# A change to a kernel

A Trainium2 kernel in raw Bass. Each change is traced through the code before it is run; then its result is given, and at the end why.

## The inputs

From the reference program:

~~~python
kernel_name = 'mk_decoder_preln_d2_seqx_r8_5553f2'
~~~

The reference program's inputs, by name, type and shape:

~~~text
x: float32 [16, 128, 128]
ctx_768: float32 [16, 128, 96]
L0_attn_w_qkv: float32 [128, 384]
L0_attn_w_out: float32 [128, 128]
L0_attn_b_out: float32 [128]
L0_xattn_Wq: float32 [128, 128]
L0_xattn_bq: float32 [128]
L0_xattn_Wk: float32 [96, 128]
L0_xattn_bk: float32 [128]
L0_xattn_Wv: float32 [96, 128]
L0_xattn_bv: float32 [128]
L0_xattn_Wo: float32 [128, 128]
L0_xattn_bo: float32 [128]
L0_ffn_Wg: float32 [128, 8]
L0_ffn_bg: float32 [8]
L0_ffn_W1: float32 [8, 128, 512]
L0_ffn_b1: float32 [8, 512]
L0_ffn_W2: float32 [8, 512, 128]
L0_ffn_b2: float32 [8, 128]
L1_attn_Wq: float32 [128, 1024]
L1_attn_Wkv: float32 [128, 2048]
L1_attn_Wo: float32 [1024, 128]
L1_xattn_Wv: float32 [64, 128]
L1_xattn_bv: float32 [64]
L1_xattn_Wt: float32 [64, 96]
L1_xattn_bt: float32 [64]
L1_ffn_w_gate: float32 [352, 128]
L1_ffn_w_up: float32 [352, 128]
L1_ffn_w_down: float32 [128, 352]
~~~

## The kernel

This version passes the check below. Parts that the changes do not touch are left out, as marked.

~~~python
from contextlib import ExitStack
import concourse.bass as bass
from concourse import mybir
F32 = mybir.dt.float32
F32R = mybir.dt.float32r
BF16 = mybir.dt.bfloat16
ALU = mybir.AluOpType
ACT = mybir.ActivationFunctionType
AX = mybir.AxisListType
B = 16
S = 128
D = 128
C = 96
E = 8
H = 16
HD = D // H
NG = 4
# ... lines 18 to 21 left out
def wait(eng, sem, t, per=1, plus=0):
    value = per * t + plus
    if isinstance(value, int) and value <= 0:
        return
    eng.wait_ge(sem, value)
# ... lines 27 to 35 left out
def valid(t, count):
    return not isinstance(t, int) or 0 <= t < count
def loop_staged(eng, count, step, ahead=2, behind=1):
    last = count - 1 - ahead
    start = behind if behind % 2 else behind + 1
    stop = start + (last - start + 1) // 2 * 2
    for t in range(-ahead, start):
        step(t, t % 2)
    with eng.Fori(start, stop - 1, 2) as t:
        step(t, start % 2)
        step(t + 1, (start + 1) % 2)
    for t in range(stop, count + behind):
        step(t, t % 2)
# ... lines 49 to 54 left out
def give_back(nc, *stages):
    nc.all_engine_barrier()
    nc.clear_and_free_semaphores([x for s in stages for x in s.values()])
    nc.all_engine_barrier()
def load_block(nc, M, d):
    with ExitStack() as ctx:
        s = semaphores(nc, "load", "x consts cleared stats aggr mv")
        with nc.Block() as block:
            @block.sync
            def _(sp):
                for q in range(4):
                    sp.dma_start(M.x[:, 4 * q:4 * q + 4, :],
                                 d["x"][4 * q:4 * q + 4].rearrange("b p d -> p b d")).then_inc(s["x"], 16)
                sp.wait_ge(s["x"], 64)
            @block.scalar
            def _(act):
                act.dma_start(M.ident[:, :], d["ident"]).then_inc(s["consts"], 16)
                act.dma_start(M.signs[:, :], d["signs"]).then_inc(s["consts"], 16)
                act.wait_ge(s["consts"], 32)
            @block.gpsimd
            def _(pool):
                nc.gpsimd.memset(M.ones[:, :], 1.0).then_inc(s["cleared"], 1)
                nc.gpsimd.memset(M.head_ones[:, :], 0.0).then_inc(s["cleared"], 1)
                for p in range(2):
                    nc.gpsimd.memset(M.kxx[p][:, :, :, :].bitcast(F32), 0.0).then_inc(s["cleared"], 1)
                    nc.gpsimd.memset(M.qxx[p][:, :, :, :].bitcast(F32), 0.0).then_inc(s["cleared"], 1)
                    nc.gpsimd.memset(M.v_exp[p][:, :, :], 0.0).then_inc(s["cleared"], 1)
                pool.wait_ge(s["cleared"], 8)
                nc.gpsimd.memset(diagonal(M.head_ones[:, :].rearrange("p (g c) -> p g c", g=1)), 1.0).then_inc(s["cleared"], 1)
                pool.wait_ge(s["cleared"], 9)
            @block.vector
            def _(dve):
                dve.wait_ge(s["x"], 64)
                with dve.Fori(0, B) as t:
                    wait(dve, s["aggr"], t)
                    nc.vector.bn_stats(M.stats[:, :], M.x[:, t, :]).then_inc(s["stats"], 1)
                    wait(dve, s["stats"], t, plus=1)
                    rest(dve, M)
                    nc.vector.bn_aggr(M.mv1[:, :], M.stats[:, :]).then_inc(s["aggr"], 1)
                    wait(dve, s["aggr"], t, plus=1)
                    nc.vector.tensor_copy(M.mv[:, t, :], M.mv1[:, :]).then_inc(s["mv"], 1)
                dve.wait_ge(s["mv"], B)
def scales_block(nc, M, tag):
    with ExitStack() as ctx:
        s = semaphores(nc, tag, "var root done")
        with nc.Block() as block:
            @block.vector
            def _(dve):
                nc.vector.tensor_scalar(M.rstd[:, :, 0], M.mv[:, :, 1], EPS_LN, None, ALU.add).then_inc(s["var"], 1)
                dve.wait_ge(s["root"], 1)
                nc.vector.reciprocal(M.rstd[:, :, 0], M.root[:, :]).then_inc(s["done"], 1)
                dve.wait_ge(s["done"], 1)
            @block.scalar
            def _(act):
                act.wait_ge(s["var"], 1)
                nc.scalar.activation(M.root[:, :], M.rstd[:, :, 0], ACT.Sqrt).then_inc(s["root"], 1)
def layer0_attention(nc, M, d, tag, cross):
# ... lines 112 to 118 stand in the diff
        wk = sb("wk", [KC, NG, 128])
        wv = sb("wv", [KC, D])
        wo = sb("wo", [D, D])
        bo = sb("bo", [1, D])
        bq = sb("bq", [1, NG, 128])
        xn, xt = sb("xn", [S, D]), sb("xt", [D, S])
        cb, ct = sb("cb", [S, C]), sb("ct", [C + 1, S])
        q_hi, k_hi = sb("q_hi", [128, NG, S], F32R), sb("k_hi", [128, NG, S], F32R)
        qx = [sb(f"qx{p}", [128, NG, S], F32R) for p in range(2)]
        kx = [sb(f"kx{p}", [128, NG, S], F32R) for p in range(2)]
        row = [sb(f"row{p}", [128, H * S], F32R) for p in range(2)]
        side = sb("side", [128, S], F32R)
        sidef = sb("sidef", [128, S])
        upper = sb("upper", [128, NG * S], BF16)
# ... lines 133 to 135 left out
        mt = sb("mt", [H, S], F32R)
        mt_lo = sb("mt_lo", [H, S], F32R)
        lt, lt_hi, lt_lo = sb("lt", [H, S]), sb("lt_hi", [H, S], F32R), sb("lt_lo", [H, S], F32R)
        probs = [sb(f"probs{p}", [S, NG, NG * S]) for p in range(2)]
        rden, on = sb("rden", [128, S]), sb("on", [128, S])
        kxx, qxx, v_exp, ones, x, ident = M.kxx, M.qxx, M.v_exp, M.ones, M.x, M.ident
        floor = M.floor
# ... lines 143 to 148 stand in the diff
            def _(sp):
                sp.dma_start(wq[:, :, :], d[tag + "_wq"]).then_inc(s["weights"], 16)
                sp.dma_start(wk[:, :, :], d[tag + "_wk"]).then_inc(s["weights"], 16)
                sp.dma_start(wv[:, :], d[tag + "_wv"]).then_inc(s["weights"], 16)
                sp.dma_start(wo[:, :], d[tag + "_wo"]).then_inc(s["weights"], 16)
                sp.dma_start(bo[:, :], d[tag + "_bo"]).then_inc(s["weights"], 16)
                if cross:
                    sp.dma_start(bq[:, :, :], d[tag + "_bq"]).then_inc(s["weights"], 16)
                    sp.dma_start(sidef[:, :], d["two_rows"]).then_inc(s["weights"], 16)
                else:
                    sp.dma_start(sidef[:, :], d["causal_side"]).then_inc(s["weights"], 16)
                    sp.dma_start(upperf[:, :], d["causal_upper"]).then_inc(s["weights"], 16)
# ... lines 161 to 171 stand in the diff
                        r = slice(32 * j, 32 * j + 32)
                        sp.dma_start(kxx[p][r, :, j, :].bitcast(F32), kx[p][r, :, :].bitcast(F32)).then_inc(s["kxx"], 16)
                def spread_rows(t, p):
                    wait(sp, s["mt"], t, plus=1)
                    sp.dma_start(row[p][ROW:ROW + 1, :].bitcast(F32), mt[:, :].bitcast(F32)).then_inc(s["row"], 16)
                    if cross:
                        wait(sp, s["mt_lo"], t, plus=1)
                        sp.dma_start(row[p][1:2, :].bitcast(F32), mt_lo[:, :].bitcast(F32)).then_inc(s["row"], 16)
                        wait(sp, s["lt_lo"], t, plus=1)
                        sp.dma_start(floor[p][0:1, :].bitcast(F32), lt_hi[:, :].bitcast(F32)).then_inc(s["lrow"], 16)
                        sp.dma_start(floor[p][1:2, :].bitcast(F32), lt_lo[:, :].bitcast(F32)).then_inc(s["lrow"], 16)
                sp.wait_ge(s["masks"], MASKS)
                if cross:
                    load_context(0)
                def step(t, p):
# ... lines 187 to 203 stand in the diff
                        nc.tensor.transpose(misc[0:C, 0:S], cb[:, :], ident[:, :]).then_inc(s["ct_ps"], 1)
                def queries(t):
                    wait(pe, s["xt"], t, plus=1)
                    wait(pe, s["kx"], t)
                    for g in range(NG):
                        o = qk_bank[:, g * S:(g + 1) * S]
                        mm = nc.tensor.matmul(o, wq[:, g, :], xt[:, :], start=True, stop=not cross)
# ... lines 211 to 223 stand in the diff
                    mm.then_inc(s["k_ps"], 1)
                def maxima(t, p, g):
                    if g == 0:
                        wait(pe, s["kxx"], t, per=64, plus=64)
                    wait(pe, s["maxed"], t, per=NG, plus=g - 1)
                    o = smax_bank[g % 2]
                    mm = nc.tensor.matmul(o[:, :], qx[p][:, g, :], kxx[p][:, g, :, :], start=True, stop=cross)
                    if not cross:
# ... lines 232 to 241 stand in the diff
                        wait(pe, s["maxed"], t, per=NG, plus=NG)
                    nc.tensor.transpose(misc[0:H, 0:S], m[:, :], ident[:, :]).then_inc(s["mt_ps"], 1)
                def scores(t, p, g):
                    if g == 0:
                        wait(pe, s["qxx"], t, per=64, plus=64)
                        wait(pe, s["row"], t, per=32 if cross else 16, plus=32 if cross else 16)
                        if cross:
                            wait(pe, s["lrow"], t, per=32, plus=32)
                    wait(pe, s["probs"], t, per=NG, plus=g - 1)
                    o = st_bank[g % 2]
                    nc.tensor.matmul(o[:, :], kx[p][:, g, :], qxx[p][:, g, :, :], start=True, stop=False)
                    nc.tensor.matmul(o[:, :], side[:, :], row[p][:, g * 512:(g + 1) * 512],
                                     start=False, stop=True).then_inc(s["st_ps"], 1)
                    if cross:
# ... lines 256 to 309 stand in the diff
                        nc.scalar.activation(ct[0:C, :], misc[0:C, 0:S], ACT.Copy).then_inc(s["ct"], 1)
                def high_queries(t):
                    wait(act, s["q_ps"], t, plus=1)
                    wait(act, s["qx"], t)
                    nc.scalar.activation(q_hi[:, :, :], qk_bank[:, :], ACT.Copy).then_inc(s["q_hi"], 1)
                def high_keys(t):
                    wait(act, s["k_ps"], t, plus=1)
                    wait(act, s["kx"], t)
                    nc.scalar.activation(k_hi[:, :, :], qk_bank[:, :], ACT.Copy).then_inc(s["k_hi"], 1)
                def exps(t, p, g):
                    wait(act, s["pv"], t, plus=-1)
                    wait(act, s["st_ps"], t, per=NG, plus=g + 1)
                    nc.scalar.activation(probs[p][:, g, :], st_bank[g % 2][:, :], ACT.Exp, scale=SCALE0).then_inc(s["probs"], 1)
                def turn_maxima(t):
                    wait(act, s["mt_ps"], t, plus=1)
                    wait(act, s["row"], t, per=32 if cross else 16)
                    nc.scalar.activation(mt[:, :], misc[0:H, 0:S], ACT.Copy).then_inc(s["mt"], 1)
                    if cross:
                        wait(act, s["lt_lo"], t)
                        nc.scalar.activation(lt[:, :], misc[0:H, 0:S], ACT.Exp, bias=M.minus_clamp[0:H, :],
                                             scale=SCALE0).then_inc(s["lt"], 1)
                        wait(act, s["lt"], t, plus=1)
# ... lines 332 to 345 stand in the diff
                    if valid(t, B):
# ... lines 347 to 352 stand in the diff
                grouped = lambda b: b[:, :].rearrange("p (g s) -> p g s", g=NG)
                def normalise(t):
                    wait(dve, s["xt_ps"], t)
                    nc.vector.tensor_scalar(xn[:, :], x[:, t, :], M.mv[:, t, 0:1], M.rstd[:, t, :],
                                            ALU.subtract, ALU.mult).then_inc(s["xn"], 1)
# ... lines 358 to 374 stand in the diff
                    mx = m_raw if cross else m
                    if g == 0:
                        wait(dve, s["m_clip" if cross else "mt_ps"], t)
                    wait(dve, s["smax_ps"], t, per=NG, plus=g + 1)
                    nc.vector.tensor_reduce(mx[:, 4 * g:4 * g + 4], smax_bank[g % 2][:, :].rearrange("p (j k) -> p j k", j=4),
                                            AX.X, ALU.max, negate=True).then_inc(s["maxed"], 1)
                    if cross and g == NG - 1:
                        wait(dve, s["maxed"], t, per=NG, plus=NG)
                        wait(dve, s["mt_ps"], t)
                        nc.vector.tensor_scalar(m[:, :], m_raw[:, :], CLAMP / SCALE0, -CLAMP / SCALE0,
                                                ALU.min, ALU.max).then_inc(s["m_clip"], 1)
                def turn_maxima(t):
                    wait(dve, s["lt"], t, plus=1)
                    wait(dve, s["row"], t, per=32)
                    nc.vector.tensor_tensor(mt_lo[:, :], misc[0:H, 0:S], mt[:, :].bitcast(F32), ALU.subtract).then_inc(s["mt_lo"], 1)
                    wait(dve, s["lt_hi"], t, plus=1)
                    wait(dve, s["lrow"], t, per=32)
                    nc.vector.tensor_tensor(lt_lo[:, :], lt[:, :], lt_hi[:, :].bitcast(F32), ALU.subtract).then_inc(s["lt_lo"], 1)
                def clip(t, p, g):
                    wait(dve, s["probs"], t, per=NG, plus=g + 1)
                    wait(dve, s["l_ps"], t, per=NG, plus=g + 1)
                    nc.vector.scalar_tensor_tensor(probs[p][:, g, :], probs[p][:, g, :], 1.0, l_bank[:, :],
                                                   ALU.min, ALU.max).then_inc(s["clipped"], 1)
                def finish(t):
                    wait(dve, s["pv"], t, plus=1)
                    nc.vector.reciprocal(rden[:, :], pv_bank[:, S:2 * S]).then_inc(s["rden"], 1)
                    wait(dve, s["rden"], t, plus=1)
                    wait(dve, s["y_ps"], t)
                    nc.vector.tensor_tensor(on[:, :], pv_bank[:, 0:S], rden[:, :], ALU.mult).then_inc(s["o_norm"], 1)
                def residual(t):
                    wait(dve, s["y_ps"], t, plus=1)
                    nc.vector.tensor_tensor(x[:, t, :], x[:, t, :], misc[:, 0:D], ALU.add).then_inc(s["x_done"], 1)
                    wait(dve, s["x_done"], t, plus=1)
                    row_statistics(nc, M, dve, s, t)
# ... lines 409 to 411 left out
                for p in range(2):
                    if cross:
                        nc.vector.memset(row[p][:, :].bitcast(F32), 0.0).then_inc(s["masks"], 1)
                        nc.vector.memset(floor[p][:, :].bitcast(F32), 0.0).then_inc(s["masks"], 1)
                    else:
                        nc.vector.tensor_scalar(row[p][:, :].rearrange("p (h q) -> p h q", h=H),
                                                ident[:, :].rearrange("p (a q) -> p a q", a=1).broadcast_to([S, H, S]),
                                                -BIG, None, ALU.mult).then_inc(s["masks"], 1)
                if cross:
                    nc.vector.memset(ct[C:C + 1, :], 1.0).then_inc(s["masks"], 1)
                    nc.vector.memset(M.minus_clamp[:, :], -CLAMP).then_inc(s["masks"], 1)
                else:
                    nc.vector.tensor_scalar(upper[:, :].rearrange("p (j k) -> p j k", j=4),
                                            upperf[:, :].rearrange("p (a k) -> p a k", a=1).broadcast_to([S, 4, S]),
# ... lines 426 to 449 stand in the diff
                        expand_values(t + 2, p)
                    if valid(t + 3, B):
                        normalise(t + 3)
                loop_staged(dve, B, step)
                dve.wait_ge(s["mv"], B)
    M.mv, M.mv_next = M.mv_next, M.mv
# ... lines 456 to 459 left out
def gate_block(nc, M, d):
    with ExitStack() as ctx:
        sb = lambda n, shape, dt=F32: ctx.enter_context(nc.sbuf_tensor(f"gate_{n}", shape, dt))
        s = semaphores(nc, "gate", """load w2 xn xt_ps xt hi lo logit_ps logits step exps sel_ps selt b2_ps x_done
            w_hi w_lo""")
        wg, bg, b2, falling = sb("wg", [D, E]), sb("bg", [1, E]), sb("b2", [E, D]), sb("falling", [S, E])
        xn, xt = [sb(f"xn{j}", [S, D]) for j in range(4)], sb("xt", [D, 4 * S])
# ... lines 467 to 472 left out
        with nc.Block() as block:
            @block.sync
            def _(sp):
                for n, t in (("gate_wg", wg), ("gate_bg", bg), ("gate_b2", b2), ("falling", falling)):
                    sp.dma_start(t[:, :], d[n]).then_inc(s["load"], 16)
                sp.dma_start(M.w1[:, :, :], d["w1"]).then_inc(s["w2"], 16)
                sp.dma_start(M.w2[:, :, :, :], d["w2"]).then_inc(s["w2"], 16)
                sp.dma_start(M.b1[:, :, :], d["b1"]).then_inc(s["w2"], 16)
                sp.wait_ge(s["w2"], 48)
            @block.gpsimd
            def _(pool):
                pass
            @block.tensor
            def _(pe):
                pe.wait_ge(s["load"], 64)
                with pe.Fori(0, NB) as q:
                    wait(pe, s["hi"], q)
                    wait(pe, s["lo"], q)
                    for j in range(4):
                        wait(pe, s["xn"], q, per=4, plus=j + 1)
                        nc.tensor.transpose(turn[:, j * S:(j + 1) * S], xn[j][:, :], M.ident[:, :]).then_inc(s["xt_ps"], 1)
                    wait(pe, s["xt"], q, plus=1)
                    wait(pe, s["logits"], q)
                    for j in range(4):
                        o = logit_bank[:, j * E:(j + 1) * E]
                        nc.tensor.matmul(o, xt[:, j * S:(j + 1) * S], wg[:, :], start=True, stop=False)
                        mm = nc.tensor.matmul(o, M.ones[0:1, 0:S], bg[:, :], start=False, stop=True)
                    mm.then_inc(s["logit_ps"], 1)
                pe.wait_ge(s["step"], 19)
                with pe.Fori(0, NB) as q:
                    wait(pe, s["x_done"], q, per=4)
                    wait(pe, s["selt"], q)
                    for j in range(4):
                        wait(pe, s["xn"], q, per=4, plus=4 * NB + j + 1)
                        nc.tensor.transpose(selt_bank[0:E, j * S:(j + 1) * S], xn[j][:, 0:E], M.ident[:, :]).then_inc(s["sel_ps"], 1)
                    wait(pe, s["selt"], q, plus=1)
                    for j in range(4):
                        mm = nc.tensor.matmul(b2_bank[:, j * S:(j + 1) * S], selt[:, j * S:(j + 1) * S], b2[:, :], start=True, stop=True)
                    mm.then_inc(s["b2_ps"], 1)
            @block.scalar
            def _(act):
                with act.Fori(0, NB) as q:
                    wait(act, s["xt_ps"], q, per=4, plus=4)
                    wait(act, s["logit_ps"], q)
                    nc.scalar.activation(xt[:, :], turn[:, :], ACT.Copy).then_inc(s["xt"], 1)
                    nc.scalar.activation(M.xt_hi[:, q, :], turn[:, :], ACT.Copy).then_inc(s["hi"], 1)
# ... lines 519 to 521 left out
                nc.scalar.activation(M.w1_hi[:, :, :], M.w1[:, :, :], ACT.Copy).then_inc(s["w_hi"], 1)
                with act.Fori(0, NB) as q:
                    wait(act, s["sel_ps"], q, per=4, plus=4)
                    wait(act, s["b2_ps"], q)
                    nc.scalar.activation(selt[:, :], selt_bank[0:E, :], ACT.Copy).then_inc(s["selt"], 1)
            @block.vector
            def _(dve):
                with dve.Fori(0, NB) as q:
                    wait(dve, s["xt_ps"], q, per=4)
                    for j in range(4):
                        nc.vector.tensor_scalar(xn[j][:, :], M.x[:, 4 * q + j, :], M.mv[:, 4 * q + j, 0:1],
                                                M.rstd[:, 4 * q + j, :], ALU.subtract, ALU.mult).then_inc(s["xn"], 1)
# ... lines 534 to 574 left out
                dve.wait_ge(s["xt_ps"], 4 * NB)
                with dve.Fori(0, NB) as q:
                    for j in range(4):
                        wait(dve, s["sel_ps"], q, per=4, plus=0)
                        V.tensor_copy(xn[j][:, 0:E], M.sel[:, 4 * q + j, :]).then_inc(s["xn"], 1)
                    wait(dve, s["b2_ps"], q, plus=1)
                    for j in range(4):
                        V.tensor_tensor(M.x[:, 4 * q + j, :], M.x[:, 4 * q + j, :], b2_bank[:, j * S:(j + 1) * S], ALU.add).then_inc(s["x_done"], 1)
                dve.wait_ge(s["x_done"], B)
                dve.wait_ge(s["w_lo"], 1)
def expert_block(nc, M, d):
    with ExitStack() as ctx:
        sb = lambda n, shape, dt=F32: ctx.enter_context(nc.sbuf_tensor(f"experts_{n}", shape, dt))
        s = semaphores(nc, "experts", "up h down x_done stats aggr mv")
# ... lines 589 to 591 left out
        with nc.Block() as block:
            @block.tensor
            def _(pe):
                def up(q, e):
                    for c in range(4):
                        wait(pe, s["h"], q, per=4 * E, plus=4 * e + c - 3)
                        o, w = up_bank[c], slice(c * 128, (c + 1) * 128)
# ... lines 599 to 601 left out
                def down(q, e):
                    wait(pe, s["h"], q, per=4 * E, plus=4 * e + 4)
                    wait(pe, s["x_done"], q, per=4 * E, plus=4 * e - 4)
                    for j in range(4):
                        for c in range(4):
                            mm = nc.tensor.matmul(down_bank[e % 2][:, j * S:(j + 1) * S], h[e % 2][:, c, j * S:(j + 1) * S],
                                                  M.w2[:, e, c, :], start=(c == 0), stop=(c == 3))
                    mm.then_inc(s["down"], 1)
# ... lines 610 to 636 left out
            def _(dve):
                def take(q, e):
                    wait(dve, s["down"], q, per=E, plus=e + 1)
                    for j in range(4):
                        if e > 0:
                            wait(dve, s["x_done"], q, per=4 * E, plus=4 * e + j - 3)
                        nc.vector.scalar_tensor_tensor(M.x[:, 4 * q + j, :], down_bank[e % 2][:, j * S:(j + 1) * S],
                                                       M.sel[:, 4 * q + j, e:e + 1], M.x[:, 4 * q + j, :],
                                                       ALU.mult, ALU.add).then_inc(s["x_done"], 1)
                with dve.Fori(0, NB) as q:
                    for e in range(E):
                        take(q, e)
                    for j in range(4):
                        wait(dve, s["x_done"], q, per=4 * E, plus=4 * E)
                        row_statistics(nc, M, dve, s, 4 * q + j)
                dve.wait_ge(s["mv"], B)
    M.mv, M.mv_next = M.mv_next, M.mv
def turn_block(nc, M, tag, write):
    with ExitStack() as ctx:
        s = semaphores(nc, tag, "xn xt_ps out")
        xn = [ctx.enter_context(nc.sbuf_tensor(f"{tag}_xn{p}", [S, D], F32)) for p in range(2)]
        with nc.Block() as block:
            @block.vector
            def _(dve):
                def pair(t0):
                    for p in range(2):
                        t = t0 + p
                        wait(dve, s["xt_ps"], t0, plus=p - 1)
                        nc.vector.tensor_scalar(xn[p][:, :], M.x[:, t, :], M.mv[:, t, 0:1], M.rstd[:, t, :],
                                                ALU.subtract, ALU.mult).then_inc(s["xn"], 1)
                pairs(dve, B, pair)
            @block.tensor
            def _(pe):
                def pair(t0):
                    for p in range(2):
                        wait(pe, s["xn"], t0, plus=p + 1)
                        wait(pe, s["out"], t0, plus=p - 1)
                        nc.tensor.transpose(M.bank[p][:, 0:S], xn[p][:, :], M.ident[:, :]).then_inc(s["xt_ps"], 1)
                pairs(pe, B, pair)
            @block.scalar
            def _(act):
                def pair(t0):
                    for p in range(2):
                        wait(act, s["xt_ps"], t0, plus=p + 1)
                        nc.scalar.activation(write(t0 + p), M.bank[p][:, 0:S], ACT.Copy).then_inc(s["out"], 1)
                pairs(act, B, pair)
def batch_attention(nc, M, d):
    with ExitStack() as ctx:
# ... lines 685 to 687 left out
        PAIR, HB = H // 2, 64
# ... lines 689 to 695 left out
        row = [sb(f"row{p}", [128, H * S], F32R) for p in range(2)]
# ... lines 697 to 699 left out
        m, mt = sb("m", [S, H]), sb("mt", [H, S], F32R)
        probs = sb("probs", [S, H, S])
        rden, on = sb("rden", [128, 4 * S]), sb("on", [128, PAIR, S])
        xt, yt = M.xt_all, M.yt_all
        smax_bank, st_bank, ring, o_bank, den_bank = M.bank[0:2], M.bank[2:4], (M.bank[4], M.bank[7]), M.bank[5], M.bank[6]
        G = 16
        with nc.Block() as block:
# ... lines 707 to 719 left out
            def _(pool):
                for p in range(2):
                    nc.gpsimd.memset(qe[p][:, :, :, :], 0.0).then_inc(s["masks"], 1)
                with pool.Fori(0, G) as t:
                    wait(pool, s["proj"], t, per=6)
                    nc.gpsimd.tensor_copy(xg[:, :], xt[:, bass.ds(8 * t, 8), :]).then_inc(s["xg"], 1)
            @block.tensor
            def _(pe):
                def project(t, p):
                    wait(pe, s["xg"], t, plus=1)
                    for half in range(2):
# ... lines 731 to 734 left out
                        for r in range(4):
                            mm = nc.tensor.matmul(ring[half][:, r * S:(r + 1) * S], wq[:, 4 * half + r, :], xg[:, :], start=True, stop=True)
                        mm.then_inc(s["proj"], 1)
                    for half in range(2):
                        wait(pe, s["qe"], t, per=4, plus=2 * half + 2)
                        for r in range(4):
                            mm = nc.tensor.matmul(ring[half][:, r * S:(r + 1) * S], wk[:, 4 * half + r, :], xg[:, :], start=True, stop=True)
# ... lines 742 to 746 left out
                def maxima(t, p):
                    wait(pe, s["qb"], t, plus=1)
                    wait(pe, s["kb"], t, plus=1)
                    for g in range(4):
                        wait(pe, s["red"], t, per=4, plus=g - 1)
                        for j in range(4):
                            h = 4 * g + j
                            mm = nc.tensor.matmul(smax_bank[g % 2][:, j * S:(j + 1) * S], qb[:, h // 2, h % 2, :], kb[:, h // 2, :],
                                                  start=True, stop=True)
                        mm.then_inc(s["smax_ps"], 1)
                def turn_maxima(t, p):
                    wait(pe, s["vt"], t, per=2, plus=2)
                    wait(pe, s["maxed"], t, plus=1)
                    nc.tensor.transpose(ring[0][0:H, 0:S], m[:, :], M.ident[:, :]).then_inc(s["mt_ps"], 1)
                def scores(t, p):
# ... lines 762 to 772 left out
                def values(t, p, half):
                    wait(pe, s["probs"], t, per=4, plus=2 * half + 2)
                    wait(pe, s["on"], t, per=2, plus=half)
                    for bank, weights in ((o_bank, vt[p]), (den_bank, None)):
                        for r in range(4):
                            for j in range(2):
                                h = 8 * half + 2 * r + j
                                w = M.ones[:, 0:HB] if weights is None else weights[:, h * HB:(h + 1) * HB]
                                mm = nc.tensor.matmul(bank[HB * j:HB * j + HB, r * S:(r + 1) * S], w, probs[:, h, :], start=True, stop=True)
                    mm.then_inc(s["pv"], 1)
                def result(t, p, more):
                    wait(pe, s["on"], t, per=2, plus=2)
                    if more:
                        wait(pe, s["vt"], t, per=2, plus=4)
                    for r in range(PAIR):
                        mm = nc.tensor.matmul(ring[1][:, 0:S], wo[:, r, :], on[:, r, :], start=(r == 0), stop=(r == PAIR - 1))
                    mm.then_inc(s["y_ps"], 1)
# ... lines 790 to 795 left out
                def step(t, p):
                    project(t + 1, 1 - p)
                    scores(t, p)
                    maxima(t + 1, 1 - p)
                    values(t, p, 0)
                    turn_maxima(t + 1, 1 - p)
                    values(t, p, 1)
                    result(t, p, True)
# ... lines 804 to 810 left out
            def _(act):
# ... lines 812 to 825 left out
                def turn_maxima(t, p):
                    wait(act, s["mt_ps"], t, plus=1)
                    wait(act, s["row"], t, per=16)
                    nc.scalar.activation(mt[:, :], ring[0][0:H, 0:S], ACT.Copy).then_inc(s["mt"], 1)
                def result(t, p):
                    wait(act, s["y_ps"], t, plus=1)
                    nc.scalar.activation(yt[:, bass.ds(8 * t, 8), :], ring[1][:, 0:S].rearrange("p (s i) -> p s i", i=B),
                                         ACT.Copy).then_inc(s["y"], 1)
# ... lines 834 to 837 left out
                def step(t, p):
                    queries(t + 1, 1 - p)
                    exps(t, p)
                    turn_maxima(t + 1, 1 - p)
                    result(t, p)
# ... lines 843 to 847 left out
            def _(dve):
# ... lines 849 to 862 left out
                def maxima(t, p):
# ... lines 864 to 874 left out
                    nc.vector.tensor_reduce(m[:, :], mx[:, :, :], AX.X, ALU.max, negate=True).then_inc(s["maxed"], 1)
# ... lines 876 to 892 left out
                def step(t, p):
                    operands(t + 1, 1 - p)
                    maxima(t + 1, 1 - p)
                    finish(t, p, 0)
                    finish(t, p, 1)
# ... lines 898 to 901 left out
def back_block(nc, M, tag):
    with ExitStack() as ctx:
        s = semaphores(nc, tag, "y_ps x_done stats aggr mv part")
        part = [ctx.enter_context(nc.sbuf_tensor(f"{tag}_part{p}", [D, S], F32)) for p in range(2)]
        with nc.Block() as block:
            @block.scalar
            def _(act):
                def pair(t0):
                    for p in range(2):
                        wait(act, s["y_ps"], t0, plus=p - 1)
                        nc.scalar.activation(part[p][:, :], M.yt_all[:, :, t0 + p], ACT.Copy).then_inc(s["part"], 1)
                pairs(act, B, pair)
            @block.tensor
            def _(pe):
                def pair(t0):
                    for p in range(2):
                        wait(pe, s["part"], t0, plus=p + 1)
                        wait(pe, s["x_done"], t0, plus=p - 1)
                        nc.tensor.transpose(M.bank[p][:, 0:D], part[p][:, :], M.ident[:, :]).then_inc(s["y_ps"], 1)
                pairs(pe, B, pair)
            @block.vector
            def _(dve):
                def pair(t0):
                    for p in range(2):
                        t = t0 + p
                        wait(dve, s["y_ps"], t0, plus=p + 1)
                        nc.vector.tensor_tensor(M.x[:, t, :], M.x[:, t, :], M.bank[p][:, 0:D], ALU.add).then_inc(s["x_done"], 1)
                        wait(dve, s["x_done"], t0, plus=p + 1)
                        row_statistics(nc, M, dve, s, t)
                pairs(dve, B, pair)
                dve.wait_ge(s["mv"], B)
    M.mv, M.mv_next = M.mv_next, M.mv
# ... lines 934 to 940 left out
    nc.vector.tensor_copy(M.mv_next[:, t, :], M.mv1[:, :]).then_inc(s["mv"], 1)
    wait(dve, s["mv"], t, plus=1)
def cosine_block(nc, M, d):
    with ExitStack() as ctx:
# ... lines 945 to 950 left out
        xn, xt, cb, ct = sb("xn", [S, D]), sb("xt", [D, S]), sb("cb", [S, C]), sb("ct", [C, S])
# ... lines 952 to 958 left out
            def _(sp):
                for n, t in (("cos_wv", wv), ("cos_wt", wt), ("cos_bias", bias)):
                    sp.dma_start(t[:, :], d[n]).then_inc(s["load"], 16)
                def context(t, p):
                    wait(sp, s["ct_ps"], t, plus=-1)
                    sp.dma_start(cb[p][:, :], d["ctx"][t, :, :]).then_inc((s["cload0"], s["cload1"])[p], 16)
                loop(sp, lambda: context(0, 0), lambda t, p: context(t + 1, 1 - p), lambda t, p: None)
# ... lines 966 to 970 left out
                    nc.tensor.transpose(x_bank[:, 0:S], xn[p][:, :], M.ident[:, :]).then_inc(s["xt_ps"], 1)
# ... lines 972 to 991 left out
                def step(t, p):
                    front(t + 1, 1 - p)
                    back(t, p)
# ... lines 995 to 1015 left out
                def step(t, p):
                    front(t + 1, 1 - p)
                    back(t, p)
# ... lines 1019 to 1034 left out
                    nc.vector.tensor_tensor(M.x[:, t, :], M.x[:, t, :], cosine[p][:, :], ALU.add).then_inc(s["x_done"], 1)
                    wait(dve, s["x_done"], t, plus=1)
                    row_statistics(nc, M, dve, s, t)
                def step(t, p):
                    front(t + 1, 1 - p)
                    back(t, p)
# ... lines 1041 to 1044 left out
    M.mv, M.mv_next = M.mv_next, M.mv
# ... lines 1046 to 1060 left out
I = 352
IC = (128, 128, 96)
def fp4_rows_block(nc, M, d):
    with ExitStack() as ctx:
# ... lines 1065 to 1067 left out
        xn, a, sign, tmp = (sb(n, [S, B * D]) for n in ("xn", "a", "sign", "tmp"))
# ... lines 1069 to 1073 left out
        with nc.Block() as block:
            @block.sync
            def _(sp):
                sp.dma_start(w[:, :, :], d["mlp_w"]).then_inc(s["load"], 16)
                sp.dma_start(wd[:, :], d["mlp_wd"]).then_inc(s["load"], 16)
# ... lines 1079 to 1115 left out
            def _(pe):
                pe.wait_ge(s["step"], 20)
                for n in range(2):
                    at = 0
                    for c, rows in enumerate(IC):
                        k = (3 * n + c) * D
                        mm = nc.tensor.transpose(M.bank[n][:, at:at + rows], wq[0:rows, k:k + D], M.ident[0:rows, 0:rows])
# ... lines 1123 to 1125 left out
                for c, rows in enumerate(IC):
                    if rows < 128:
                        nc.tensor.transpose(M.bank[2][:, c * D:(c + 1) * D], dq[:, 0:128], M.ident[:, :])
                    mm = nc.tensor.transpose(M.bank[2][0:rows, c * D:(c + 1) * D], dq[:, at:at + rows], M.ident[:, :])
                    at += rows
                mm.then_inc(s["turned"], 1)
def mlp_block(nc, M, d, out):
    with ExitStack() as ctx:
        sb = lambda n, shape, dt=F32: [ctx.enter_context(nc.sbuf_tensor(f"mlp_{n}{p}", shape, dt)) for p in range(2)]
        s = semaphores(nc, "mlp", """xcopy xt_ps xt gate_ps up_ps silu h parts step ht_ps ht y_ps x_done out""")
        xs, xt, g, h, a, sign = sb("xs", [S, D]), sb("xt", [D, S]), sb("g", [S, I]), sb("h", [S, I]), sb("a", [S, I]), sb("sign", [S, I])
# ... lines 1137 to 1141 left out
        with nc.Block() as block:
            @block.gpsimd
            def _(pool):
                def copy(t, p):
                    wait(pool, s["xt_ps"], t, plus=-1)
                    nc.gpsimd.tensor_copy(xs[p][:, :], M.xq[:, t, :]).then_inc(s["xcopy"], 1)
                loop_pairs(pool, B, lambda: copy(0, 0), lambda t, p: copy(t + 1, 1 - p), lambda t, p: None)
            @block.tensor
            def _(pe):
# ... lines 1151 to 1153 left out
                    nc.tensor.transpose(x_bank[:, 0:S], xs[p][:, :], M.ident[:, :]).then_inc(s["xt_ps"], 1)
# ... lines 1155 to 1158 left out
                def back(t, p):
# ... lines 1160 to 1162 left out
                    for c, rows in enumerate(IC):
                        mm = nc.tensor.transpose(ht_bank[0:rows, c * S:(c + 1) * S], hq[p][:, at:at + rows], M.ident[:, :])
# ... lines 1165 to 1168 left out
                    for c, rows in enumerate(IC):
                        mm = nc.tensor.matmul(y_bank[:, 0:D], ht[p][0:rows, c, :], M.down_w[0:rows, c, :], start=(c == 0), stop=(c == 2))
                    mm.then_inc(s["y_ps"], 1)
                def step(t, p):
                    front(t + 1, 1 - p)
                    back(t, p)
# ... lines 1175 to 1197 left out
                def step(t, p):
                    front(t + 1, 1 - p)
                    middle(t + 1, 1 - p)
                    back(t, p)
# ... lines 1202 to 1220 left out
                    nc.vector.tensor_tensor(M.x[:, t, :], M.x[:, t, :], y_bank[:, 0:D], ALU.add).then_inc(s["x_done"], 1)
                def step(t, p):
                    gate(t + 1, 1 - p)
                    quantise(t, p)
                    back(t, p)
# ... lines 1226 to 1230 left out
            def _(sp):
                for q in range(4):
                    sp.wait_ge(s["x_done"], 4 * q + 4)
                    sp.dma_start(out[4 * q:4 * q + 4].rearrange("b p d -> p b d"),
                                 M.x[:, 4 * q:4 * q + 4, :]).then_inc(s["out"], 16)
                sp.wait_ge(s["out"], 64)
# ... lines 1237 to 1241 left out
            def _(sp):
                for q in range(4):
                    sp.dma_start(out[4 * q:4 * q + 4].rearrange("b p d -> p b d"),
                                 M.x[:, 4 * q:4 * q + 4, :]).then_inc(s["out"], 16)
                sp.wait_ge(s["out"], 64)
class Memory:
    pass
def build(nc, d, out, stop=99):
    M = Memory()
    with ExitStack() as ctx:
        sb = lambda n, shape, dt=F32: ctx.enter_context(nc.sbuf_tensor(n, shape, dt))
        M.bank = [ctx.enter_context(nc.psum_tensor(f"bank{i}", [128, 512], F32)) for i in range(8)]
        M.x = sb("x", [S, B, D])
        M.scrap = sb("scrap", [1, 1])
        M.stats, M.mv1 = sb("stats", [S, 6]), sb("mv1", [S, 2])
        M.mv, M.mv_next = sb("mv_a", [S, B, 2]), sb("mv_b", [S, B, 2])
        M.root, M.rstd = sb("root", [S, B]), sb("rstd", [S, B, 1])
        M.ident = sb("ident", [128, 128])
        M.signs = sb("signs", [128, 2])
        M.ones = sb("ones", [128, 128])
        M.head_ones = sb("head_ones", [128, 128])
# ... lines 1263 to 1318 left out
def layout(i):
    import numpy as np
    row = np.arange(128)
# ... lines 1322 to 1345 left out
    HB = 64
# ... lines 1347 to 1363 left out
~~~

## The check

Each version is built for the chip and then run in the instruction-level simulator with its race detector on. The run must end, and the outputs must be finite and agree with the reference within bounds. A version can fail by a data race, a semaphore race, a deadlock, NaN or inf, wrong values, a read of memory that it has not written, or a refusal by the build. The simulator fills memory that was never written with NaN and refuses most reads of bytes that still belong to an earlier tile.

## Change 1, to the kernel above

~~~diff
--- before.py
+++ after.py
@@ -112,7 +112,7 @@
     with ExitStack() as ctx:
         sb = lambda n, shape, dt=F32: ctx.enter_context(nc.sbuf_tensor(f"{tag}_{n}", shape, dt))
         s = semaphores(nc, tag, """weights masks xn xt_ps xt q_ps q_hi qx qxx k_ps k_hi kx kxx v_ps v_exp
-            smax_ps maxed m_clip mt_ps mt mt_hi mt_lo row st_ps probs pv rden o_norm y_ps x_done stats aggr mv
+            smax_ps maxed m_clip mt_ps mt mt_hi mt_lo row st_ps probs weighted pv rden o_norm y_ps x_done stats aggr mv
             cload ct_ps ct lt_hi lt_lo lt lrow l_ps clipped""")
         KC = C + 1 if cross else D
         wq = sb("wq", [D, NG, 128])
@@ -143,6 +143,8 @@
         MASKS = 7 if cross else 5
         smax_bank, st_bank, qk_bank, pv_bank, l_bank, misc = (
             M.bank[0:2], M.bank[2:4], M.bank[4], M.bank[5], M.bank[6], M.bank[7])
+        xt_bank = misc if cross else l_bank
+        kv = ct if cross else xt
         ROW = 0 if cross else S - 1
         with nc.Block() as block:
             @block.sync
@@ -161,11 +163,6 @@
                 def load_context(t):
                     wait(sp, s["ct_ps"], t)
                     sp.dma_start(cb[:, :], d["ctx"][t, :, :]).then_inc(s["cload"], 16)
-                def spread_queries(t, p):
-                    wait(sp, s["qx"], t, plus=1)
-                    for j in range(4):
-                        r = slice(32 * j, 32 * j + 32)
-                        sp.dma_start(qxx[p][r, :, j, :].bitcast(F32), qx[p][r, :, :].bitcast(F32)).then_inc(s["qxx"], 16)
                 def spread_keys(t, p):
                     wait(sp, s["kx"], t, plus=1)
                     for j in range(4):
@@ -187,17 +184,27 @@
                     if valid(t + 1, B):
                         spread_rows(t + 1, 1 - p)
                     if valid(t + 2, B):
-                        spread_queries(t + 2, p)
                         spread_keys(t + 2, p)
                     if cross and valid(t + 3, B):
                         load_context(t + 3)
                 loop_staged(sp, B, step)
+            @block.gpsimd
+            def _(pool):
+                def spread_queries(t, p):
+                    wait(pool, s["qx"], t, plus=1)
+                    for j in range(4):
+                        r = slice(32 * j, 32 * j + 32)
+                        pool.dma_start(qxx[p][r, :, j, :].bitcast(F32), qx[p][r, :, :].bitcast(F32)).then_inc(s["qxx"], 16)
+                def step(t, p):
+                    if valid(t + 2, B):
+                        spread_queries(t + 2, p)
+                loop_staged(pool, B, step)
             @block.tensor
             def _(pe):
                 def turn_x(t):
                     wait(pe, s["xn"], t, plus=1)
-                    wait(pe, s["x_done"], t, plus=-2)
-                    nc.tensor.transpose(misc[:, 0:S], xn[:, :], ident[:, :]).then_inc(s["xt_ps"], 1)
+                    wait(pe, s["v_exp"], t)
+                    nc.tensor.transpose(xt_bank[:, 0:S], xn[:, :], ident[:, :]).then_inc(s["xt_ps"], 1)
                     if cross:
                         wait(pe, s["cload"], t, per=16, plus=16)
                         wait(pe, s["xt"], t, plus=1)
@@ -211,13 +218,13 @@
                         if cross:
                             mm = nc.tensor.matmul(o, bq[:, g, :], ones[0:1, 0:S], start=False, stop=True)
                     mm.then_inc(s["q_ps"], 1)
-                def keys_values(t):
-                    if cross:
-                        wait(pe, s["ct"], t, plus=1)
-                    kv = ct if cross else xt
+                def project_values(t):
                     if valid(t - 1, B):
                         wait(pe, s["lt_lo" if cross else "mt"], t)
                     nc.tensor.matmul(misc[:, 0:D], kv[:, :], wv[:, :], start=True, stop=True).then_inc(s["v_ps"], 1)
+                def keys(t):
+                    if cross:
+                        wait(pe, s["ct"], t, plus=1)
                     wait(pe, s["qx"], t, plus=1)
                     for g in range(NG):
                         mm = nc.tensor.matmul(qk_bank[:, g * S:(g + 1) * S], wk[:, g, :], kv[:, :], start=True, stop=True)
@@ -232,10 +239,7 @@
                         mm = nc.tensor.matmul(o[:, :], identb[:, :], upper[:, :], start=False, stop=True)
                     mm.then_inc(s["smax_ps"], 1)
                 def turn_maxima(t):
-                    if valid(t + 1, B):
-                        wait(pe, s["ct" if cross else "xt"], t, plus=2)
-                    else:
-                        wait(pe, s["x_done"], t, plus=-1)
+                    wait(pe, s["x_done"], t, plus=-1)
                     if cross:
                         wait(pe, s["m_clip"], t, plus=1)
                     else:
@@ -256,54 +260,65 @@
                         wait(pe, s["clipped"], t, per=NG, plus=g)
                         nc.tensor.matmul(l_bank[:, :], side[:, :], floor[p][:, g * 512:(g + 1) * 512],
                                          start=True, stop=True).then_inc(s["l_ps"], 1)
-                def values(t, p):
-                    wait(pe, s["v_exp"], t, plus=1)
-                    wait(pe, s["clipped" if cross else "probs"], t, per=NG, plus=NG)
-                    wait(pe, s["o_norm"], t)
-                    for part in range(2):
-                        for j in range(4):
-                            for g in range(NG):
-                                w = v_exp[p][:, 4 * g + j, :] if part == 0 else M.head_ones[:, 32 * j:32 * j + 32]
-                                mm = nc.tensor.matmul(pv_bank[32 * g:32 * g + 32, part * S:(part + 1) * S], w,
-                                                      probs[p][:, g, j * S:(j + 1) * S], start=(j == 0), stop=(j == 3))
-                    mm.then_inc(s["pv"], 1)
+                def values(t, p, part):
+                    if part == 0:
+                        wait(pe, s["v_exp"], t, plus=1)
+                        wait(pe, s["clipped" if cross else "probs"], t, per=NG, plus=NG)
+                        wait(pe, s["o_norm"], t)
+                    for j in range(4):
+                        for g in range(NG):
+                            w = v_exp[p][:, 4 * g + j, :] if part == 0 else M.head_ones[:, 32 * j:32 * j + 32]
+                            mm = nc.tensor.matmul(pv_bank[32 * g:32 * g + 32, part * S:(part + 1) * S], w,
+                                                  probs[p][:, g, j * S:(j + 1) * S], start=(j == 0), stop=(j == 3))
+                    mm.then_inc(s["pv" if part else "weighted"], 1)
                 def result(t):
                     wait(pe, s["o_norm"], t, plus=1)
-                    if valid(t + 2, B):
-                        wait(pe, s["v_exp"], t, plus=3)
+                    if valid(t + 3, B):
+                        wait(pe, s["ct" if cross else "xt"], t, plus=4)
+                    else:
+                        wait(pe, s["v_exp"], B)
+                        wait(pe, s["lt_lo" if cross else "mt"], t, plus=2)
                     nc.tensor.matmul(misc[:, 0:D], on[:, :], wo[:, :], start=True, stop=False)
                     nc.tensor.matmul(misc[:, 0:D], ones[0:1, 0:S], bo[:, :], start=False, stop=True).then_inc(s["y_ps"], 1)
                 pe.wait_ge(s["weights"], 16 * 7)
                 pe.wait_ge(s["masks"], MASKS)
                 def step(t, p):
-                    for g in range(NG):
-                        if valid(t + 1, B):
-                            maxima(t + 1, 1 - p, g)
-                        if g == 1 and valid(t - 1, B):
-                            result(t - 1)
-                        if g >= 2 and valid(t, B):
-                            scores(t, p, g - 2)
                     if valid(t + 2, B):
                         turn_x(t + 2)
-                    if valid(t + 1, B):
-                        turn_maxima(t + 1)
+                    if valid(t, B):
+                        scores(t, p, 0)
+                        scores(t, p, 1)
+                    if valid(t - 1, B):
+                        result(t - 1)
                     if valid(t, B):
                         scores(t, p, 2)
                     if valid(t + 2, B):
                         queries(t + 2)
                     if valid(t, B):
                         scores(t, p, 3)
+                    if valid(t + 1, B):
+                        maxima(t + 1, 1 - p, 0)
+                        maxima(t + 1, 1 - p, 1)
                     if valid(t + 2, B):
-                        keys_values(t + 2)
+                        keys(t + 2)
+                    if valid(t + 1, B):
+                        maxima(t + 1, 1 - p, 2)
+                        maxima(t + 1, 1 - p, 3)
                     if valid(t, B):
-                        values(t, p)
+                        values(t, p, 0)
+                    if valid(t + 1, B):
+                        turn_maxima(t + 1)
+                    if valid(t, B):
+                        values(t, p, 1)
+                    if valid(t + 2, B):
+                        project_values(t + 2)
                 loop_staged(pe, B, step)
             @block.scalar
             def _(act):
                 def turn_x(t):
                     wait(act, s["xt_ps"], t, plus=1)
                     wait(act, s["q_ps" if cross else "k_ps"], t)
-                    nc.scalar.activation(xt[:, :], misc[:, 0:S], ACT.Copy).then_inc(s["xt"], 1)
+                    nc.scalar.activation(xt[:, :], xt_bank[:, 0:S], ACT.Copy).then_inc(s["xt"], 1)
                     if cross:
                         wait(act, s["ct_ps"], t, plus=1)
                         wait(act, s["k_ps"], t)
@@ -332,14 +347,11 @@
                         wait(act, s["lrow"], t, per=32)
                         nc.scalar.activation(lt_hi[:, :], lt[:, :], ACT.Copy).then_inc(s["lt_hi"], 1)
                 def step(t, p):
+                    if valid(t + 2, B):
+                        turn_x(t + 2)
                     if valid(t, B):
                         exps(t, p, 0)
                         exps(t, p, 1)
-                    if valid(t + 2, B):
-                        turn_x(t + 2)
-                    if valid(t + 1, B):
-                        turn_maxima(t + 1)
-                    if valid(t, B):
                         exps(t, p, 2)
                     if valid(t + 2, B):
                         high_queries(t + 2)
@@ -347,6 +359,8 @@
                         exps(t, p, 3)
                     if valid(t + 2, B):
                         high_keys(t + 2)
+                    if valid(t + 1, B):
+                        turn_maxima(t + 1)
                 loop_staged(act, B, step)
             @block.vector
             def _(dve):
@@ -358,17 +372,17 @@
                 def stack_queries(t, p):
                     wait(dve, s["q_hi"], t, plus=1)
                     wait(dve, s["st_ps"], t, per=NG, plus=-NG)
-                    wait(dve, s["qxx"], t, per=64, plus=-64)
+                    wait(dve, s["qxx"], t, per=64)
                     nc.vector.scalar_tensor_tensor(qx[p][:, :, :], q_hi[:, :, :].bitcast(F32), M.signs[:, 0:1], grouped(qk_bank),
                                                    ALU.mult, ALU.add).then_inc(s["qx"], 1)
                 def stack_keys(t, p):
                     wait(dve, s["k_hi"], t, plus=1)
-                    wait(dve, s["kxx"], t, per=64, plus=-64)
+                    wait(dve, s["kxx"], t, per=64)
                     nc.vector.scalar_tensor_tensor(kx[p][:, :, :], k_hi[:, :, :].bitcast(F32), M.signs[:, 1:2], grouped(qk_bank),
                                                    ALU.mult, ALU.add).then_inc(s["kx"], 1)
                 def expand_values(t, p):
                     wait(dve, s["v_ps"], t, plus=1)
-                    wait(dve, s["pv"], t, plus=-1)
+                    wait(dve, s["weighted"], t, plus=-1)
                     o = diagonal(v_exp[p][:, :, :].rearrange("p (g j) c -> p g (j c)", j=4))
                     nc.vector.tensor_copy(o, misc[:, 0:D].rearrange("p (g j c) -> p g j c", g=4, j=4)).then_inc(s["v_exp"], 1)
                 def maxima(t, g):
@@ -426,24 +440,24 @@
                                             -BIG, None, ALU.mult).then_inc(s["masks"], 1)
                     nc.vector.tensor_copy(identb[:, :], ident[:, :]).then_inc(s["masks"], 1)
                 def step(t, p):
-                    for g in range(NG):
-                        if valid(t + 1, B):
-                            maxima(t + 1, g)
-                        if g == 1 and valid(t - 1, B):
-                            residual(t - 1)
                     if cross and valid(t, B):
                         clip(t, p, 0)
                         clip(t, p, 1)
-                    if cross and valid(t + 1, B):
-                        turn_maxima(t + 1)
+                    if valid(t - 1, B):
+                        residual(t - 1)
                     if cross and valid(t, B):
                         clip(t, p, 2)
                     if valid(t + 2, B):
                         stack_queries(t + 2, p)
                     if cross and valid(t, B):
                         clip(t, p, 3)
+                    if valid(t + 1, B):
+                        for g in range(NG):
+                            maxima(t + 1, g)
                     if valid(t + 2, B):
                         stack_keys(t + 2, p)
+                    if cross and valid(t + 1, B):
+                        turn_maxima(t + 1)
                     if valid(t, B):
                         finish(t)
                     if valid(t + 2, B):
~~~

### Trace

1. Hunks in order:
   - Adds semaphore `weighted`.
   - Sets `xt_bank` (misc = bank 7 for cross, `l_bank` = bank 6 for self) and `kv`.
   - Moves `spread_queries` from the sync queue to gpsimd.
   - `turn_x` now waits on `v_exp` instead of `x_done`.
   - `keys_values` splits into `project_values` (misc, `v_ps`) and `keys` (`qk_bank`, `k_ps`).
   - PE `turn_maxima` waits only `x_done` plus -1 before the `m` wait.
   - `values` splits by part: part 0 increments `weighted`, part 1 increments `pv`.
   - `result` waits `ct`/`xt` plus 4, else `v_exp` B and `lt_lo`/`mt` plus 2.
   - PE, scalar and vector steps are reordered; the scalar engine reads `xt_bank`.
   - `stack_queries` and `stack_keys` wait 64·t on their DMA counts; `expand_values` waits on `weighted`.

2. Loop range. `loop_staged(pe, B, step)` with B = 16, ahead 2, behind 1 gives last = 13, start = 1, stop = 1 + 13 // 2 * 2 = 13. Steps -2, -1 and 0 are unrolled, Fori covers steps 1..12, and steps 13..16 are unrolled with integer t. Step 16 exists, so `result(15)` runs there.

3. Queries through gpsimd. Does qxx[p] get overwritten while read? `spread_queries(t+2)` waits `qx` at t+3. `stack_queries(t+2)` first waits `st_ps` at 4(t+2)-4 = 4t+4, so all scores of t have finished reading qxx[p]. For t+2 = 2 that is 4, which is scores(0,3). The DMA of item t+1 is complete at 64(t+2), which the new wait demands; for item 2 it is 128 after two items of 64. No later item's DMA can fill that count, because it needs a later `qx`. The move is an SBUF to SBUF copy with both sides viewed as F32, so no cast, and the software queue takes it. Closed by `wait(dve, s["qxx"], t, per=64)` and the `st_ps` wait.

4. qx[p] against PE `maxima(t)`: the DVE's own `maxima(t, 3)` in step t-1 waited `smax_ps` at 4t+4, and that precedes `stack_queries(t+2)`. kx[p] is read by scores(t), covered by the same `st_ps` wait. kxx[p] is read by maxima(t), also done by then.

5. Misc in the self form, step t. The last writer is `project_values(t+1)`, and `turn_x(t+2)` waits `v_exp` at t+2, so its reader is done. `result(t-1)` follows on PE. `turn_maxima(t+1)` waits `x_done` at t, so residual(t-1) has read misc. `project_values(t+2)` waits `mt` at t+2, so the copy of turn_maxima(t+1) has read misc. At step -2, item 0 skips that wait and misc has no earlier use in this form.

6. Misc in the cross form. `turn_x(t+2)` writes misc after `v_exp` t+2, then the context transpose waits `xt` t+3. `result(t-1)` waits `ct` at (t-1)+4 = t+3, so the scalar copy has finished. `project_values` waits `lt_lo`, which the DVE raises after `mt_lo` has read misc; its `lt` wait covers the scalar reads. At item 0, the preceding `keys(0)` waited `ct` at 1. These orders hold.

7. xt in the self form: could the scalar `turn_x(t+2)` overwrite xt while `project_values(t+1)` reads it? `k_ps` does not cover that read now. However `xt_ps` t+3 comes from a transpose that waited `v_exp` t+2, which follows `v_ps` t+2. Closed by `wait(pe, s["v_exp"], t)`. In self form `l_bank` takes only this transpose; the next transpose of it follows `v_exp`, hence `v_ps`, hence the xt copy.

8. v_exp[p] and `weighted`: `expand_values(t+2)` waits `weighted` at t+1, meaning part 0 of item t is done. Part 1 reads head_ones and probs only; `exps(t+2)` waits `pv` at t+1. No gap there.

9. Cycle check in a middle step. scores(t,3) needs probs 2 and (cross) clip 2, which the DVE places before `stack_queries`, and the scalar engine runs exps 2 before `high_queries`. PE keys(t+2) needs `qx`, issued before the DVE maxima. PE maxima 2 and 3 need `maxed`, before `stack_keys`. The steady state moves.

10. End of `result`, its argument named u. In step t, u = t-1.
   - Step 13, u = 12: `valid(15, B)` is true, waiting `xt` at 16, reached by item 15.
   - Step 14, u = 13: the else branch, `v_exp` 16, `mt` 15. Item 15 was projected in step 13; turn_maxima(14) ran in step 13. Met.
   - Step 15, u = 14: `mt` 16, raised for item 15 in step 14. Met.
   - Step 16, u = 15: `wait(pe, s["lt_lo" if cross else "mt"], t, plus=2)` asks for 17.

11. Can `mt` reach 17? Its increment is the scalar copy in `turn_maxima`, called under `valid(t + 1, B)` for t = -1..14, which is 16 times. `lt_lo` is likewise raised by the DVE `turn_maxima` under the same guard, 16 times. `wait` drops only integer values ≤ 0; it does not clamp 17. No later item and no other printed line raises either. PE therefore stops before the last `misc` matmuls, `y_ps` stays at 15, and DVE `residual(15)` waits for `y_ps` 16. The final `dve.wait_ge(s["mv"], B)` never passes.

12. Weighing: the copies, bank handovers and SBUF reuse traced above close. The unmet wait of 17 against 16 is certain on every schedule, in the first attention block of this form, at its last step. The forecast is a hang at `result(15)`.

Verdict before the run: it deadlocks (chance of passing: 3 in 100).

### Result

The version deadlocked.

~~~text
DeadlockException: Deadlock detected!
simulate(): machine quiescent with 19 timeline(s) still parked — deadlock:
  The program has branches, so an instruction said to be still to come may never run.
  Core 0: PE is stuck at I-825 (Matmult, kernel.py:281): self_mt (Sem128) is 16 and must be >= 17. Everything found on this core that adds to it has run; ACT I-993 (Activation, kernel.py:341) is the last in program order.
  Core 0: DVE is stuck at I-1318 (TensorTensor, kernel.py:420): self_y_ps 
~~~

## Trying a fix

Steps 10 and 11 found it: self_mt is 16, PE's Matmult needs 17, and result(15) asks 15 + 2. The cut DVE line names self_y_ps, likely residual(15). The wait must stop at the 16 existing copies; capping it covers lt_lo too and keeps results 13 and 14 guarded.

~~~diff
--- before.py
+++ after.py
@@ -278,5 +278,5 @@
                     else:
                         wait(pe, s["v_exp"], B)
-                        wait(pe, s["lt_lo" if cross else "mt"], t, plus=2)
+                        wait(pe, s["lt_lo" if cross else "mt"], min(t + 2, B))
                     nc.tensor.matmul(misc[:, 0:D], on[:, :], wo[:, :], start=True, stop=False)
                     nc.tensor.matmul(misc[:, 0:D], ones[0:1, 0:S], bo[:, :], start=False, stop=True).then_inc(s["y_ps"], 1)
~~~

Results 13, 14 and 15 now ask 15, 16 and 16, all reached. The else branch sees only integers, so min is safe. Result(15) also waits o_norm 16, raised by finish(15) after the DVE waited x_done 15, so residual(14) has read misc. The remaining risk is a fault in the reordered cross form that the hang hid; its handovers of misc and the DMA counts close by the code. Chance of passing: 88 in 100.

The patched version passed the check.

The run confirms that waits for 15, 16 and 16 let the build that the check runs end with right values; it was not run on a chip. The patch cures the fault: the wait still guards every existing copy and asks for none beyond the last. It gives up no part of the change. The message shows that the check built the self form; no printed line shows whether it built the cross form too, so the `lt_lo` side is not proven on its own.

## Why change 1 failed

The deciding rule is arithmetic in the code: a wait for at least a count passes only if that many increments exist, and the helper `wait` clamps nothing from above. Before the change `result` asked for no count of `mt` or `lt_lo`, and its `v_exp` wait stood under `valid(t + 2, B)`. A chip would hang too: the Trainium skill's page on debugging hangs lists an unsatisfiable semaphore wait among the causes.

The trace in hindsight. The forecast before the run was right, and steps 10 and 11 decided it; they hold on recount. The pass of the patched version supports, for the simulator only, the closures of steps 3 to 9 that the built program exercises, since it keeps those lines. The trace named no second fault and none showed. Step 12 did not say which form meets the fault; the message shows the self form.

To carry over. When a wait is added to a tail branch of a staged loop, evaluate its value at the last item and compare it with the number of increments the producer's own guard allows, here 17 against 16.
